# A change to a kernel

A Trainium2 kernel in Tile. Each change is traced through the code before it is run; then its result is given, and at the end why.

## The inputs

From the reference program:

~~~python
kernel_name = 'mk_gnn_preln_d1_gnn_r8_954763'
_drawn_inputs = setup_inputs
def setup_inputs(seed: int=0):
    np.random.seed(seed)
    _w = jnp.asarray
    def _rec_inputs():
        import jax
        import jax.numpy as jnp
        _gk = jax.random.key(seed)
        x = -0.000202 + 1 * jax.random.normal(jax.random.fold_in(_gk, 1), (12500, 128), jnp.float32)
        src = jax.random.randint(jax.random.fold_in(_gk, 2), (400000,), 0, 12500, jnp.int32)
        dst = jax.random.randint(jax.random.fold_in(_gk, 3), (400000,), 0, 12500, jnp.int32)
        _o = jnp.argsort(dst, stable=True)
        src = src[_o]
        dst = dst[_o]
        return (x, src, dst)
    x, src, dst = _rec_inputs()
    def _L0_gnn_setup():
        import jax, jax.numpy as jnp
        import numpy as np
        N_NODES = 6250
        N_EDGES = 100000
        DIM = 128
        BN_EPS = 1e-05
        key = jax.random.key(seed)
        ks = jax.random.split(key, 12)
        d = DIM
        s = 1.0 / np.sqrt(d)
        x = jax.random.normal(ks[0], (N_NODES, d), dtype=jnp.float32)
        edge_index = jax.random.randint(ks[1], (2, N_EDGES), 0, N_NODES, dtype=jnp.int64)
        W_msg = jax.random.uniform(ks[2], (d, d), jnp.float32, -s, s)
        b_msg = jax.random.uniform(ks[3], (d,), jnp.float32, -s, s)
        sa = 1.0 / np.sqrt(2 * d)
        W_att = jax.random.uniform(ks[4], (2 * d, 1), jnp.float32, -sa, sa)
        b_att = jax.random.uniform(ks[5], (1,), jnp.float32, -sa, sa)
        W_ih = jax.random.uniform(ks[6], (3 * d, d), jnp.float32, -s, s)
        b_ih = jax.random.uniform(ks[7], (3 * d,), jnp.float32, -s, s)
        W_hh = jax.random.uniform(ks[8], (3 * d, d), jnp.float32, -s, s)
        b_hh = jax.random.uniform(ks[9], (3 * d,), jnp.float32, -s, s)
        gamma = jnp.ones((d,), jnp.float32)
        beta = jnp.zeros((d,), jnp.float32)
        return {'x': x, 'edge_index': edge_index, 'W_msg': W_msg, 'b_msg': b_msg, 'W_att': W_att, 'b_att': b_att, 'W_ih': W_ih, 'b_ih': b_ih, 'W_hh': W_hh, 'b_hh': b_hh, 'gamma': gamma, 'beta': beta}
    _L0_gnn_all = _L0_gnn_setup()
    _L0_gnn_in = {k: v for k, v in _L0_gnn_all.items() if k in ('W_msg', 'b_msg', 'W_att', 'b_att', 'W_ih', 'b_ih', 'W_hh', 'b_hh', 'gamma', 'beta')}
    del _L0_gnn_all
    return {'x': x, 'src': src, 'dst': dst, 'L0_gnn_W_msg': _L0_gnn_in['W_msg'], 'L0_gnn_b_msg': _L0_gnn_in['b_msg'], 'L0_gnn_W_att': _L0_gnn_in['W_att'], 'L0_gnn_b_att': _L0_gnn_in['b_att'], 'L0_gnn_W_ih': _L0_gnn_in['W_ih'], 'L0_gnn_b_ih': _L0_gnn_in['b_ih'], 'L0_gnn_W_hh': _L0_gnn_in['W_hh'], 'L0_gnn_b_hh': _L0_gnn_in['b_hh'], 'L0_gnn_gamma': _L0_gnn_in['gamma'], 'L0_gnn_beta': _L0_gnn_in['beta']}
def setup_inputs(seed=0):
    import zlib
    import numpy as np
    out = dict(_drawn_inputs(seed))
    spreads = {'L0_gnn_gamma': (1.0, 0.2), 'L0_gnn_beta': (0.0, 0.1)}
    factors = {'L0_gnn_b_ih': 4.688, 'L0_gnn_b_hh': 4.889}
    for name, (base, spread) in spreads.items():
        noise = np.random.default_rng([zlib.crc32(name.encode()), seed]).standard_normal(out[name].shape)
        drawn = base * np.exp(spread * noise) if base else spread * noise
        out[name] = jnp.asarray(drawn.astype(out[name].dtype))
    for name, factor in factors.items():
        out[name] = (out[name] * factor).astype(out[name].dtype)
    return out
~~~

## The kernel

This version passes the check below.

~~~python
from contextlib import ExitStack
import concourse.bass as bass
import concourse.tile as tile
from concourse import mybir
from concourse._compat import with_exitstack
F32 = mybir.dt.float32
BF16 = mybir.dt.bfloat16
I32 = mybir.dt.int32
AF = mybir.ActivationFunctionType
OP = mybir.AluOpType
PSUM = bass.MemoryType.PSUM
DRAM = bass.MemoryType.DRAM
N = 12500
D = 128
E = 400000
P = 128
NB = -(-N // P)
NBF = N // P
REM = N - NBF * P
NCH = E // P
G = 512
NG = -(-N // G)
TW = 130
LN_EPS = 1e-5
BN_EPS = 1e-5
PER = N // NCH
XB = 44
D0 = XB * P
SL = 64
NT0 = -(-(P // PER * XB + 47) // P)
W = 96
C0 = (D0 - W // 2) // PER
T0 = C0 // P
NT = NCH // P
RT = NCH - NT * P
HH = NB // 2
NSTEP = 16
LAG = 5
K4 = 4
NC4 = -(-(NCH - C0) // K4) * K4
XAHEAD = 4
AHEAD = 8
HOT = [-13 + 7 * i // 2 for i in range(NSTEP // 2)]
CAHEAD = 2
EARLY = 80
def win0(c):
    return min(max(PER * c + 2 - W // 2, D0), N - W)
def rows(ap, offset, dims):
    return bass.AP(tensor=ap.tensor, offset=ap.offset + offset, ap=dims)
@with_exitstack
def gnn_kernel(ctx: ExitStack, tc: tile.TileContext, x, src, dst, w_msg, b_msg, w_att, b_att,
               w_ih, b_ih, w_hh, b_hh, gamma, beta, pairs, out):
    nc = tc.nc
    const = ctx.enter_context(tc.tile_pool(name="const", bufs=1))
    dram = ctx.enter_context(tc.tile_pool(name="dram", bufs=1, space=DRAM))
    table = dram.tile([N, TW], F32, name="table")
    hTd = dram.tile([P, N], F32, name="hTd")
    hnd = dram.tile([P, N], F32, name="hnd")
    lhd = dram.tile([P, XB * 2 * SL], BF16, name="lhd")
    aggd = dram.tile([N + P, D], F32, name="aggd")
    jp = const.tile([P, P], I32, name="jp")
    nc.gpsimd.iota(jp, pattern=[[1, P]], base=0, channel_multiplier=-1)
    ident = const.tile([P, P], F32, name="ident")
    nc.vector.tensor_scalar(ident, jp, 0.0, None, op0=OP.is_equal)
    iw = const.tile([P, W, 2], BF16, name="iw")
    nc.gpsimd.iota(iw, pattern=[[1, W], [0, 2]], base=0, channel_multiplier=0,
                   allow_small_or_imprecise_dtypes=True)
    ilo = const.tile([P, P, 2], BF16, name="ilo")
    nc.gpsimd.iota(ilo, pattern=[[1, P], [0, 2]], base=1, channel_multiplier=0,
                   allow_small_or_imprecise_dtypes=True)
    ihi = const.tile([P, NB, 2], BF16, name="ihi")
    nc.gpsimd.iota(ihi, pattern=[[P, NB], [0, 2]], base=0, channel_multiplier=0,
                   allow_small_or_imprecise_dtypes=True)
    wcat = const.tile([P, TW], F32, name="wcat")
    bcat = const.tile([P, TW], F32, name="bcat")
    nc.vector.memset(bcat, 0.0)
    onec = const.tile([P, 1], F32, name="onec")
    nc.vector.memset(onec, 1.0)
    epsc = const.tile([P, 1], F32, name="epsc")
    nc.vector.memset(epsc, LN_EPS)
    nc.scalar.dma_start(wcat[:, 0:D], w_msg)
    nc.scalar.dma_start(wcat[:, D:D + 1], w_att[0:D, :])
    nc.scalar.dma_start(wcat[:, D + 1:D + 2], w_att[D:2 * D, :])
    nc.scalar.dma_start(bcat[:, 0:D], rows(b_msg, 0, [[0, P], [1, D]]))
    nc.scalar.dma_start(bcat[:, D:D + 1], rows(b_att, 0, [[0, P], [1, 1]]))
    wa2 = const.tile([P, P], F32, name="wa2")
    nc.vector.tensor_copy(wa2, wcat[:, D + 1:D + 2].to_broadcast([P, P]))
    braw = const.tile([P, 6], F32, name="braw")
    gb = const.tile([P, 2], F32, name="gb")
    brz = const.tile([P, 2], F32, name="brz")
    wT = const.tile([P, 6, P], F32, name="wT")
    stats = const.tile([P, NG, 6], F32, name="stats")
    NCNT = XB // 4 + 1
    cnt = const.tile([P, NCNT], F32, name="cnt")
    okay = const.tile([1, 1], I32, name="okay")
    tab = const.tile([P, NB, TW], F32, name="tab")
    dloc = const.tile([P, NC4], BF16, name="dloc")
    sidx = const.tile([P, NCH - C0], I32, name="sidx")
    def group(g):
        return g * G, min(G, N - g * G)
    def blocks(n):
        return [(j, min(P, n - j * P)) for j in range(-(-n // P))]
    with tc.tile_pool(name="edges", bufs=1) as ep, tc.tile_pool(name="ell", bufs=4) as lp4, \
            tc.tile_pool(name="eps", bufs=2, space=PSUM) as eps, \
            tc.tile_pool(name="ln", bufs=3) as lp, \
            tc.tile_pool(name="lps", bufs=3, space=PSUM) as lps:
        smp = ep.tile([P, NT0], I32, name="smp")
        with nc.allow_non_contiguous_dma(reason="one in 128"):
            nc.sync.dma_start(smp, rows(dst, 0, [[P, P], [P * P, NT0]]))
        smf = ep.tile([P, NT0], F32, name="smf")
        nc.vector.tensor_copy(smf, smp)
        sbc = ep.tile([P, NT0 * P], F32, name="sbc")
        for t0 in range(0, NT0, 4):
            ps = eps.tile([P, 4 * P], F32, name="ps")
            n = min(4, NT0 - t0)
            for t in range(n):
                nc.tensor.matmul(ps[:, t * P:(t + 1) * P],
                                 smf[:, t0 + t:t0 + t + 1].to_broadcast([P, P]), ident,
                                 start=True, stop=True)
            nc.scalar.copy(sbc[:, t0 * P:(t0 + n) * P], ps[:, :n * P])
        pcol = ep.tile([P, XB], F32, name="pcol")
        nc.gpsimd.iota(pcol, pattern=[[P, XB]], base=0, channel_multiplier=1,
                       allow_small_or_imprecise_dtypes=True)
        ones = ep.tile([P, P], F32, name="ones")
        nc.vector.memset(ones, 1.0)
        rowf = ep.tile([P, XB], F32, name="rowf")
        rowi = ep.tile([P, XB], I32, name="rowi")
        offf = ep.tile([P, XB], F32, name="offf")
        offi = ep.tile([P, XB], I32, name="offi")
        base = ep.tile([P, XB], F32, name="base")
        nc.gpsimd.iota(base, pattern=[[P // PER, XB]], base=-16, channel_multiplier=0,
                       allow_small_or_imprecise_dtypes=True)
        nc.vector.tensor_scalar(base, base, -1.0, None, op0=OP.max)
        QS = XB // 4
        rts = {}
        def edge_rows(i):
            q = slice(i * QS, i * QS + QS)
            for b in range(q.start, q.stop):
                k0, k1 = max(32 * b - 15, 0), 32 * b + 47
                junk = lp4.tile([P, P], F32, name="junk")
                nc.vector.scalar_tensor_tensor(junk[:, :k1 - k0], sbc[:, k0:k1], pcol[:, b:b + 1],
                                               ones[:, :k1 - k0], op0=OP.is_lt, op1=OP.mult,
                                               accum_out=rowf[:, b:b + 1])
            nc.vector.tensor_add(rowf[:, q], rowf[:, q], base[:, q])
            nc.vector.tensor_scalar(rowf[:, q], rowf[:, q], 0.0, None, op0=OP.max)
            nc.vector.tensor_copy(rowi[:, q], rowf[:, q])
            for b in range(q.start, q.stop):
                rts[b] = lp4.tile([P, P], I32, name="rt", bufs=2 * QS + 2)
                nc.gpsimd.indirect_dma_start(
                    out=rts[b], out_offset=None, in_=dst.rearrange("(r c) -> r c", c=P),
                    in_offset=bass.IndirectOffsetOnAxis(ap=rowi[:, b:b + 1], axis=0))
        def offsets(i):
            q = slice(i * QS, i * QS + QS)
            for b in range(q.start, q.stop):
                junk = lp4.tile([P, P], F32, name="junk")
                nc.vector.scalar_tensor_tensor(junk, rts[b], pcol[:, b:b + 1], ones,
                                               op0=OP.is_lt, op1=OP.mult,
                                               accum_out=offf[:, b:b + 1])
            nc.vector.scalar_tensor_tensor(offf[:, q], rowf[:, q], float(P), offf[:, q],
                                           op0=OP.mult, op1=OP.add)
            nc.vector.tensor_scalar(offf[:, q], offf[:, q], float(E - SL), 2.0,
                                    op0=OP.min, op1=OP.mult)
            nc.vector.tensor_copy(offi[:, q], offf[:, q])
        stack = ep.tile([P, SL], F32, name="stack")
        nc.vector.tensor_add(stack, ident[:, 0:SL], ident[:, SL:P])
        diag = []
        for i in range(2):
            t = ep.tile([P, 4, 2, P], F32, name=f"diag{i}")
            nc.vector.memset(t, 0.0)
            diag.append(t)
        raws = {}
        def edge_slots(i):
            raws[i] = lp4.tile([P, 4, SL, 2], I32, name="raw")
            for j in range(4):
                nc.gpsimd.indirect_dma_start(
                    out=raws[i][:, j, :, :].rearrange("p s t -> p (s t)"), out_offset=None,
                    in_=pairs,
                    in_offset=bass.IndirectOffsetOnAxis(ap=offi[:, 4 * i + j:4 * i + j + 1], axis=0))
        def parts(i):
            raw, dg, b0 = raws[i], diag[i % 2], 4 * i
            hit = lp4.tile([P, 4, SL], F32, name="hit")
            nc.vector.scalar_tensor_tensor(
                hit, raw[:, :, :, 1], 0.0, pcol[:, b0:b0 + 4, None].to_broadcast([P, 4, SL]),
                op0=OP.add, op1=OP.is_equal, accum_out=cnt[:, i:i + 1])
            lo = lp4.tile([P, 4, SL], I32, name="lo")
            nc.vector.tensor_scalar(lo, raw[:, :, :, 0], P - 1, None, op0=OP.bitwise_and)
            for h in range(2):
                r = slice(h * SL, (h + 1) * SL)
                nc.vector.scalar_tensor_tensor(dg[r, :, 0, r], lo[r], 1.0, hit[r],
                                               op0=OP.add, op1=OP.mult)
                nc.vector.tensor_sub(dg[r, :, 1, r], raw[r, :, :, 0], lo[r])
            ps = eps.tile([P, 4 * P], F32, name="ps")
            for j in range(8):
                nc.tensor.matmul(ps[:, j * SL:(j + 1) * SL], dg[:, j // 2, j % 2, :], stack,
                                 start=True, stop=True)
            lh = lp4.tile([P, 4 * P], BF16, name="lhw")
            nc.scalar.copy(lh, ps)
            nc.scalar.dma_start(lhd[:, b0 * P:b0 * P + 4 * P], lh)
        nc.vector.memset(tab[:, NBF, :], 0.0)
        xts = {}
        def load_x(g):
            n0, n = group(g)
            full = n // P
            xts[g] = lp.tile([P, 4, D], F32, name="xt", bufs=XAHEAD + 2)
            nc.sync.dma_start(xts[g][:, 0:full, :],
                              x[n0:n0 + full * P, :].rearrange("(t p) d -> p t d", p=P))
            if n % P:
                nc.sync.dma_start(xts[g][:n % P, full, :], x[n0 + full * P:n0 + n, :])
        for g in range(XAHEAD):
            load_x(g)
        def table_rows(g):
            n0, n = group(g)
            bl = blocks(n)
            nb = len(bl)
            full = n // P
            if g + XAHEAD < NG:
                load_x(g + XAHEAD)
            xt = xts[g]
            mv = lp.tile([P, 4, 2], F32, name="mv")
            for j, k in bl:
                st = lp.tile([P, 6], F32, name="st")
                nc.vector.bn_stats(st[:k], xt[:k, j, :])
                nc.vector.bn_aggr(mv[:k, j, :], st[:k])
            rstd = lp.tile([P, 4, 1], F32, name="rstd")
            nmr = lp.tile([P, 4, 1], F32, name="nmr")
            for j0, j1, k in ((0, full, P), (full, nb, n % P)):
                if j0 == j1:
                    continue
                r = rstd[:k, j0:j1, :]
                nc.scalar.activation(r, mv[:k, j0:j1, 1:2], AF.Sqrt, bias=epsc[:k])
                nc.vector.reciprocal(r, r)
                nc.vector.scalar_tensor_tensor(nmr[:k, j0:j1, :], mv[:k, j0:j1, 0:1], -1.0, r,
                                               op0=OP.mult, op1=OP.mult)
            ht = lp.tile([P, 4, D], F32, name="ht")
            pt = lps.tile([P, G], F32, name="pt")
            for j, k in bl:
                nc.scalar.activation(ht[:k, j, :], xt[:k, j, :], AF.Relu,
                                     bias=nmr[:k, j, :], scale=rstd[:k, j, :])
                nc.tensor.transpose(pt[:, j * P:j * P + k], ht[:k, j, :], ident[:k, :k])
            hT = lp.tile([P, G], F32, name="hT")
            nc.scalar.copy(hT[:, :n], pt[:, :n])
            nc.sync.dma_start(hTd[:, n0:n0 + n], hT[:, :n])
            b0 = n0 // P
            for j0 in range(0, nb, 2):
                pm = lps.tile([P, 2, TW], F32, name="pm")
                for j, k in bl[j0:j0 + 2]:
                    nc.tensor.matmul(pm[:k, j - j0, :], hT[:, j * P:j * P + k], wcat,
                                     start=True, stop=True)
                ks = [k for _, k in bl[j0:j0 + 2]]
                if len(set(ks)) == 1:
                    nc.vector.tensor_add(tab[:ks[0], b0 + j0:b0 + j0 + len(ks), :],
                                         pm[:ks[0], :len(ks), :],
                                         bcat[:ks[0], None, :].to_broadcast([ks[0], len(ks), TW]))
                else:
                    for j, k in bl[j0:j0 + 2]:
                        nc.vector.tensor_add(tab[:k, b0 + j, :], pm[:k, j - j0, :], bcat[:k, :])
            nc.sync.dma_start(table[n0:n0 + full * P, :].rearrange("(t p) d -> p t d", p=P),
                              tab[:, b0:b0 + full, :])
            if n % P:
                nc.sync.dma_start(table[n0 + full * P:n0 + n, :], tab[:n % P, b0 + full, :])
        steps = [(edge_rows, 0), (edge_rows, 1), None, (offsets, 0), (edge_rows, 2), None, None,
                 (offsets, 1), (edge_rows, 3), None, None, (edge_slots, 0), (edge_slots, 1), None,
                 (offsets, 2), None, (parts, 0), (offsets, 3), (edge_slots, 2), None]
        for i in range(3, XB // 4):
            steps += [(edge_slots, i), (parts, i - 2), None] + [None] * (i % 3 == 0)
        steps += [(parts, XB // 4 - 2), (parts, XB // 4 - 1)]
        g = 0
        for s in steps:
            if s is not None:
                s[0](s[1])
            elif g < NG:
                table_rows(g)
                g += 1
        while g < NG:
            table_rows(g)
            g += 1
        w0 = ep.tile([P, NCH - C0], F32, name="w0")
        nc.gpsimd.iota(w0, pattern=[[PER, NCH - C0]], base=PER * C0 + 2 - W // 2,
                       channel_multiplier=0, allow_small_or_imprecise_dtypes=True)
        nc.vector.tensor_scalar(w0, w0, float(D0), float(N - W), op0=OP.max, op1=OP.min)
        if NC4 > NCH - C0:
            nc.vector.memset(dloc[:, NCH - C0:NC4], -1.0)
        for name, e in (("s", src), ("d", dst)):
            nt = NT - T0
            raw = ep.tile([P, nt + 1, P], I32, name="raw_e")
            nc.sync.dma_start(raw[:, 0:nt, :], rows(e, T0 * P * P, [[P, P], [P * P, nt], [1, P]]))
            nc.sync.dma_start(raw[:RT, nt, :], rows(e, NT * P * P, [[P, RT], [1, P]]))
            f = ep.tile([P, nt + 1, P], F32, name="f_e")
            nc.vector.tensor_copy(f[:, 0:nt, :], raw[:, 0:nt, :])
            nc.vector.tensor_copy(f[:RT, nt, :], raw[:RT, nt, :])
            for t0 in range(0, nt + 1, 4):
                ps = eps.tile([P, 4 * P], F32, name="ps")
                n = 0
                for t in range(t0, min(t0 + 4, nt + 1)):
                    k = P if t < nt else RT
                    nc.tensor.transpose(ps[:, n:n + k], f[:k, t, :], ident[:k, :k])
                    n += k
                c = (T0 + t0) * P - C0
                o = max(0, -c)
                cs = slice(c + o, c + n)
                if name == "s":
                    nc.vector.tensor_copy(sidx[:, cs], ps[:, o:n])
                else:
                    nc.vector.tensor_sub(dloc[:, cs], ps[:, o:n], w0[:, cs])
        ge = ep.tile([P, NCH - C0], F32, name="ge")
        dl = dloc[:, 0:NCH - C0]
        nc.vector.tensor_scalar(ge, dl, 0.0, None, op0=OP.is_ge)
        nc.vector.scalar_tensor_tensor(w0, dl, float(W), ge, op0=OP.is_lt, op1=OP.mult,
                                       accum_out=cnt[:, NCNT - 1:NCNT])
        tot = ep.tile([P, 1], F32, name="tot")
        nc.vector.tensor_reduce(tot, cnt, axis=mybir.AxisListType.X, op=OP.add)
        pc = eps.tile([P, 4 * P], F32, name="ps")
        nc.tensor.matmul(pc[0:1, 0:1], tot, onec, start=True, stop=True)
        nc.vector.tensor_copy(okay, pc[0:1, 0:1])
        wraw = ep.tile([P, 6, D], F32, name="wraw")
        nc.scalar.dma_start(wraw[:, 0:3, :], w_ih.rearrange("(g p) d -> p g d", p=P))
        nc.scalar.dma_start(wraw[:, 3:6, :], w_hh.rearrange("(g p) d -> p g d", p=P))
        with nc.allow_non_contiguous_dma(reason="a few vectors"):
            nc.scalar.dma_start(braw[:, 0:3], b_ih.rearrange("(g p) -> p g", p=P))
            nc.scalar.dma_start(braw[:, 3:6], b_hh.rearrange("(g p) -> p g", p=P))
            nc.scalar.dma_start(gb[:, 0:1], rows(gamma, 0, [[1, P], [1, 1]]))
            nc.scalar.dma_start(gb[:, 1:2], rows(beta, 0, [[1, P], [1, 1]]))
        nc.vector.tensor_add(brz, braw[:, 0:2], braw[:, 3:5])
        for i in range(6):
            t = eps.tile([P, 4 * P], F32, name="ps")
            nc.tensor.transpose(t[:, :P], wraw[:, i, :], ident)
            nc.vector.tensor_copy(wT[:, i, :], t[:, :P])
    def gru_steps(pool, psum, tag, g, agg, keep=None):
        n0, n = group(g)
        h = pool.tile([P, G], F32, name="gh")[:, :n]
        nc.sync.dma_start(h, hTd[:, n0:n0 + n])
        def gate(wi, wh):
            ps = psum.tile([P, G], F32, name="gp", tag=tag)[:, :n]
            if wh is not None:
                nc.tensor.matmul(ps, wT[:, wh, :], h, start=True, stop=wi is None)
            if wi is not None:
                nc.tensor.matmul(ps, wT[:, wi, :], agg, start=wh is None, stop=True)
            return ps
        r = pool.tile([P, G], F32, name="r")[:, :n]
        z = pool.tile([P, G], F32, name="z")[:, :n]
        nc.scalar.activation(r, gate(0, 3), AF.Sigmoid, bias=brz[:, 0:1])
        yield
        nc.vector.scalar_tensor_tensor(r, gate(None, 5), braw[:, 5:6], r, op0=OP.add, op1=OP.mult)
        yield
        nc.vector.tensor_add(r, gate(2, None), r)
        nc.scalar.activation(r, r, AF.Tanh, bias=braw[:, 2:3])
        yield
        nc.scalar.activation(z, gate(1, 4), AF.Sigmoid, bias=brz[:, 1:2])
        yield
        nc.vector.tensor_sub(h, h, r)
        nc.vector.tensor_mul(h, h, z)
        hn = h if keep is None else keep[:, n0:n0 + n]
        nc.vector.tensor_add(hn, h, r)
        nc.vector.bn_stats(stats[:, g, :], hn)
        if keep is None:
            nc.sync.dma_start(hnd[:, n0:n0 + n], hn)
    def gru(*args):
        for _ in gru_steps(*args):
            pass
    def load_rows(t, g):
        n0, n = group(g)
        full = n // P
        nc.sync.dma_start(t[:, 0:full, :],
                          x[n0:n0 + full * P, :].rearrange("(t p) d -> p t d", p=P))
        if n % P:
            nc.sync.dma_start(t[:n % P, full, :], x[n0 + full * P:n0 + n, :])
    def affine(pool):
        mv = pool.tile([P, 2], F32, name="bmv", bufs=1)
        nc.vector.bn_aggr(mv, stats)
        a = pool.tile([P, 2], F32, name="ba", bufs=1)
        nc.vector.tensor_scalar(a[:, 0:1], mv[:, 1:2], BN_EPS, None, op0=OP.add)
        nc.scalar.activation(a[:, 0:1], a[:, 0:1], AF.Sqrt)
        nc.vector.reciprocal(a[:, 0:1], a[:, 0:1])
        nc.vector.tensor_mul(a[:, 0:1], a[:, 0:1], gb[:, 0:1])
        nc.vector.tensor_mul(a[:, 1:2], mv[:, 0:1], a[:, 0:1])
        nc.vector.tensor_sub(a[:, 1:2], gb[:, 1:2], a[:, 1:2])
        return a
    def finish(psum, g, a, y, xr):
        n0, n = group(g)
        full = n // P
        if g % 3 == 2:
            nc.vector.tensor_scalar(y, y, a[:, 0:1], a[:, 1:2], op0=OP.mult, op1=OP.add)
        else:
            nc.scalar.activation(y, y, AF.Identity, bias=a[:, 1:2], scale=a[:, 0:1])
        pt = psum.tile([P, 4, P], F32, name="py")
        for j, k in blocks(n):
            nc.tensor.transpose(pt[:k, j, :], y[:, j * P:j * P + k], ident)
        nc.vector.tensor_add(xr[:, 0:full, :], pt[:, 0:full, :], xr[:, 0:full, :])
        eng = nc.sync if g % 2 else nc.scalar
        eng.dma_start(out[n0:n0 + full * P, :].rearrange("(t p) d -> p t d", p=P), xr[:, 0:full, :])
        if n % P:
            k = n % P
            nc.vector.tensor_add(xr[:k, full, :], pt[:k, full, :], xr[:k, full, :])
            eng.dma_start(out[n0 + full * P:n0 + n, :], xr[:k, full, :])
    with tc.tile_pool(name="main", bufs=1) as mp, tc.tile_pool(name="gath", bufs=16) as gp, \
            tc.tile_pool(name="gps", bufs=2, space=PSUM) as gps, \
            tc.tile_pool(name="aps", bufs=1, space=PSUM) as aps:
        def counted(hp, op, cps, mps):
            bufs = [hp.tile([P, HH, P], F32, name=f"att{i}") for i in range(3)]
            a2 = acc = agg = lh = None
            hot = {}
            cnts = {}
            nxt = (0, 0)
            off = NSTEP + LAG
            for s in range(2 * XB * NSTEP + 2 * off):
                k, t = divmod(s, NSTEP)
                b, h = divmod(k, 2)
                if b < XB:
                    if (b % 4, h, t) == (0, 0, 0):
                        hb = mp.tile([P, G], F32, name="hb")
                        nc.sync.dma_start(hb, hTd[:, b * P:b * P + G])
                        a2 = mps.tile([P, G], F32, name="a2d")
                        nc.tensor.matmul(a2, wa2, hb, start=True, stop=True)
                    o = b % 4 * P
                    for i in range(HH * t // NSTEP, HH * (t + 1) // NSTEP):
                        j = h * HH + i
                        nc.scalar.activation(bufs[k % 3][:, i, :], a2[:, o:o + P], AF.Sigmoid,
                                             bias=tab[:, j, D:D + 1])
                while nxt[0] < XB and off - CAHEAD + nxt[0] * 2 * NSTEP + HOT[nxt[1]] <= s:
                    b, i = nxt
                    if (b % 4, i) == (0, 0):
                        lh = mp.tile([P, 4, 2, SL], BF16, name="lh", bufs=2)
                        nc.sync.dma_start(lh, lhd[:, b * P:b * P + 4 * P])
                    ol = op.tile([P, 4, P, 2], BF16, name="ol")
                    oh = op.tile([P, 4, NB, 2], BF16, name="oh")
                    for o, io, j, n in ((ol, ilo, 0, P), (oh, ihi, 1, NB)):
                        nc.vector.tensor_tensor(
                            o, io[:, None, :, :].to_broadcast([P, 4, n, 2]),
                            lh[:, b % 4, j, 8 * i:8 * i + 8].rearrange("p (a o f) -> p a o f", a=4, o=1)
                            .to_broadcast([P, 4, n, 2]), op=OP.is_equal)
                    hot[b, i] = ol, oh
                    nxt = (b, i + 1) if i < NSTEP // 2 - 1 else (b + 1, 0)
                k, t = divmod(s - off + CAHEAD, NSTEP)
                b, h = divmod(k, 2)
                if 0 <= b < XB:
                    e, i = t % 2, t // 2
                    ol, oh = hot[b, i]
                    r = slice(e * SL, e * SL + SL)
                    c = cps.tile([P, 8, HH], F32, name="c", tag="ring")
                    for j in range(8):
                        u, f = divmod(j, 2)
                        nc.tensor.matmul(c[:, j, :], ol[r, u, :, f],
                                         oh[r, u, h * HH:(h + 1) * HH, f], start=True, stop=True)
                    cnts[k, t] = c
                k, t = divmod(s - off, NSTEP)
                if (k, t) in cnts:
                    c = cnts.pop((k, t))
                    d0 = t % 2 * SL + t // 2 * 8
                    av = bufs[k % 3][:, :, d0:d0 + 8]
                    nc.vector.tensor_mul(av, c.rearrange("p f s -> p s f"), av)
                k, t = divmod(s - 2 * off, NSTEP)
                b, h = divmod(k, 2)
                if b >= 0:
                    if (h, t) == (0, 0):
                        acc = mps.tile([P, P], F32, name="dacc")
                    n = NSTEP - 2 if h == 0 else NSTEP
                    u = t - NSTEP + n
                    for i in range(max(HH * u // n, 0), max(HH * (u + 1) // n, 0)):
                        j = h * HH + i
                        nc.tensor.matmul(acc, tab[:, j, 0:D], bufs[k % 3][:, i, :],
                                         start=j == 0, stop=j == NB - 1)
                    if (h, t) == (1, NSTEP - 1):
                        o = b % 4 * P
                        if o == 0:
                            agg = mp.tile([P, G], F32, name="aggc")
                        nc.vector.tensor_copy(agg[:, o:o + P], acc)
                        if o + P == G:
                            todo.append(gru_steps(mp, cps, "ring", b // 4, agg))
                yield
        fin = {}
        todo = []
        gts = {}
        def gather(c):
            gts[c] = gp.tile([P, TW], F32, name="gt")
            nc.gpsimd.indirect_dma_start(
                out=gts[c], out_offset=None, in_=table,
                in_offset=bass.IndirectOffsetOnAxis(ap=sidx[:, c - C0:c - C0 + 1], axis=0))
        def gathered(cps):
            for c in range(C0, C0 + AHEAD):
                gather(c)
            last = {}
            for c in range(C0, NCH):
                for g in range(win0(c) // G, (win0(c) + W - 1) // G + 1):
                    last[g] = c
            acc = {}
            a2, s = None, -G
            for c0 in range(C0, NCH, K4):
                cs = range(c0, min(c0 + K4, NCH))
                oh = gp.tile([P, K4 // 2, W, 2], BF16, name="oh4", bufs=2)
                nc.vector.tensor_tensor(
                    oh, iw[:, None, :, :].to_broadcast([P, K4 // 2, W, 2]),
                    dloc[:, c0 - C0:c0 - C0 + K4].rearrange("p (a o f) -> p a o f", a=K4 // 2, o=1)
                    .to_broadcast([P, K4 // 2, W, 2]), op=OP.is_equal)
                sg = gp.tile([P, K4, W], F32, name="sg", bufs=3)
                for c in cs:
                    if c + AHEAD < NCH:
                        gather(c + AHEAD)
                    v = win0(c)
                    if v + W > s + G:
                        s = v
                        n = min(G, N - s)
                        hw = mp.tile([P, G], F32, name="hw")
                        nc.sync.dma_start(hw[:, :n], hTd[:, s:s + n])
                        a2 = aps.tile([P, G], F32, name="a2g")
                        nc.tensor.matmul(a2[:, :n], wa2, hw[:, :n], start=True, stop=True)
                    nc.scalar.activation(sg[:, c - c0, :], a2[:, v - s:v - s + W], AF.Sigmoid,
                                         bias=gts[c][:, D:D + 1])
                    if c == cs[-1]:
                        m = len(cs)
                        if m == K4:
                            nc.vector.tensor_mul(
                                sg.rearrange("p (a f) w -> p a f w", f=2),
                                oh.rearrange("p a w f -> p a f w"),
                                sg.rearrange("p (a f) w -> p a f w", f=2))
                        else:
                            for i in range(m):
                                nc.vector.tensor_mul(sg[:, i, :], oh[:, i // 2, :, i % 2], sg[:, i, :])
                    yield
                for c in cs:
                    gt = gts.pop(c)
                    v = win0(c)
                    g0, g1 = v // G, (v + W - 1) // G
                    for g in range(g0, g1 + 1):
                        lo, hi = max(v, g * G), min(v + W, g * G + G)
                        first = g not in acc
                        if first:
                            acc[g] = gps.tile([P, G], F32, name="acc")
                        nc.tensor.matmul(acc[g][:, lo - g * G:hi - g * G], gt[:, 0:D],
                                         sg[:, c - c0, lo - v:hi - v], start=first,
                                         stop=last[g] == c, skip_group_check=True)
                    for g in (g0, g1) if g1 > g0 else (g0,):
                        if last[g] == c:
                            n = group(g)[1]
                            ag = mp.tile([P, G], F32, name="agg")
                            nc.vector.tensor_copy(ag[:, :n], acc[g][:, :n])
                            if fin:
                                todo.append(gru_steps(mp, fin["ps"], "gp", g, ag[:, :n], fin["hn"]))
                            else:
                                todo.append(gru_steps(mp, cps, "ring", g, ag[:, :n]))
                                fin_from[0] = g + 1
        def work():
            if todo and next(todo[0], todo) is todo:
                todo.pop(0)
        fin_from = [XB // 4]
        with tc.tile_pool(name="half", bufs=1) as hp, tc.tile_pool(name="hot", bufs=9) as op, \
                tc.tile_pool(name="cps", bufs=3, space=PSUM) as cps, \
                tc.tile_pool(name="mps", bufs=1, space=PSUM) as mps:
            na = 2 * XB * NSTEP + 2 * (NSTEP + LAG)
            nb = NCH - C0 - EARLY
            cn, gs = counted(hp, op, cps, mps), gathered(cps)
            done = 0
            for i in range(nb):
                next(gs)
                work()
                while done < na * (i + 1) // nb:
                    next(cn)
                    done += 1
            while todo:
                work()
        with tc.tile_pool(name="fin", bufs=1) as fp, tc.tile_pool(name="fps", bufs=2, space=PSUM) as fps:
            fin["hn"] = fp.tile([P, N], F32, name="hn")
            fin["ps"] = fps
            xs = fp.tile([P, NB, D], F32, name="xs")
            for g in range(fin_from[0]):
                n0, n = group(g)
                nc.sync.dma_start(fin["hn"][:, n0:n0 + n], hnd[:, n0:n0 + n])
            for g in range(NG):
                load_rows(xs[:, 4 * g:min(4 * g + 4, NB), :], g)
            for _ in gs:
                work()
            while todo:
                work()
            a = affine(fp)
            for g in range(NG):
                n0, n = group(g)
                finish(fps, g, a, fin["hn"][:, n0:n0 + n], xs[:, 4 * g:min(4 * g + 4, NB), :])
    rv = nc.values_load(okay[0:1, 0:1], min_val=0, max_val=E)
    with tc.If(rv < E):
        with tc.tile_pool(name="sl", bufs=2) as sp, \
                tc.tile_pool(name="slp", bufs=1, space=PSUM) as sps:
            zero = sp.tile([P, D], F32, name="zero", bufs=1)
            nc.vector.memset(zero, 0.0)
            for r0 in range(0, N + P, P):
                k = min(P, N + P - r0)
                nc.sync.dma_start(aggd[r0:r0 + k, :], zero[:k])
            before = sp.tile([P, P], F32, name="before", bufs=1)
            nc.vector.tensor_scalar(before, jp, 0.0, None, op0=OP.is_lt)
            dump = sp.tile([P, 1], F32, name="dump", bufs=1)
            nc.gpsimd.iota(dump, pattern=[[0, 1]], base=N, channel_multiplier=1,
                           allow_small_or_imprecise_dtypes=True)
            with tc.For_i(0, E, P) as e0:
                si = sp.tile([P, 1], I32, name="si")
                di = sp.tile([P, 1], I32, name="di")
                with nc.allow_non_contiguous_dma(reason="one index per partition"):
                    nc.sync.dma_start(si, src[bass.ds(e0, P)].rearrange("(p o) -> p o", o=1))
                    nc.sync.dma_start(di, dst[bass.ds(e0, P)].rearrange("(p o) -> p o", o=1))
                gs = sp.tile([P, TW], F32, name="gs")
                gd = sp.tile([P, TW], F32, name="gd")
                ga = sp.tile([P, D], F32, name="ga")
                for t, tab, i in ((gs, table, si), (gd, table, di), (ga, aggd, di)):
                    nc.gpsimd.indirect_dma_start(
                        out=t, out_offset=None, in_=tab,
                        in_offset=bass.IndirectOffsetOnAxis(ap=i[:, 0:1], axis=0))
                att = sp.tile([P, 1], F32, name="att")
                nc.scalar.activation(att, gs[:, D:D + 1], AF.Sigmoid, bias=gd[:, D + 1:D + 2])
                nc.vector.tensor_scalar(gs[:, 0:D], gs[:, 0:D], att, None, op0=OP.mult)
                df = sp.tile([P, 1], F32, name="df")
                nc.vector.tensor_copy(df, di)
                db = sp.tile([P, P], F32, name="db")
                nc.vector.tensor_copy(db, df.to_broadcast([P, P]))
                pd = sps.tile([P, P], F32, name="pd")
                nc.tensor.transpose(pd, db, ident)
                eq = sp.tile([P, P], F32, name="eq")
                nc.vector.tensor_scalar(eq, pd, df, None, op0=OP.is_equal)
                pm = sps.tile([P, D], F32, name="pms")
                nc.tensor.matmul(pm, eq, gs[:, 0:D], start=True, stop=True)
                nc.vector.tensor_add(ga, pm, ga)
                nf = sp.tile([P, 1], F32, name="nf")
                nc.vector.scalar_tensor_tensor(db, eq, 1.0, before, op0=OP.mult, op1=OP.mult,
                                               accum_out=nf)
                dd = sp.tile([P, 1], F32, name="ddi")
                nc.vector.tensor_scalar(nf, nf, 1.0, None, op0=OP.min)
                nc.vector.tensor_sub(dd, dump, df)
                nc.vector.tensor_mul(dd, dd, nf)
                wi = sp.tile([P, 1], I32, name="wi")
                nc.vector.tensor_add(wi, dd, df)
                nc.gpsimd.indirect_dma_start(
                    out=aggd, out_offset=bass.IndirectOffsetOnAxis(ap=wi[:, 0:1], axis=0),
                    in_=ga, in_offset=None)
        with tc.tile_pool(name="sg", bufs=2) as sp, \
                tc.tile_pool(name="sgp", bufs=1, space=PSUM) as sps:
            for g in range(NG):
                n0, n = group(g)
                at = sp.tile([P, 4, D], F32, name="at")
                pt = sps.tile([P, G], F32, name="ptr")
                for j, k in blocks(n):
                    nc.sync.dma_start(at[:k, j, :], aggd[n0 + j * P:n0 + j * P + k, :])
                    nc.tensor.transpose(pt[:, j * P:j * P + k], at[:k, j, :], ident[:k, :k])
                agg = sp.tile([P, G], F32, name="agg2")
                nc.vector.tensor_copy(agg[:, :n], pt[:, :n])
                gru(sp, sps, "gp", g, agg[:, :n])
            a = affine(sp)
            for g in range(NG):
                n0, n = group(g)
                y = sp.tile([P, G], F32, name="y")
                nc.sync.dma_start(y[:, :n], hnd[:, n0:n0 + n])
                xr = sp.tile([P, 4, D], F32, name="xr")
                load_rows(xr, g)
                finish(sps, g, a, y[:, :n], xr)
_INS = ["x", "src", "dst", "L0_gnn_W_msg", "L0_gnn_b_msg", "L0_gnn_W_att", "L0_gnn_b_att", "L0_gnn_W_ih",
        "L0_gnn_b_ih", "L0_gnn_W_hh", "L0_gnn_b_hh", "L0_gnn_gamma", "L0_gnn_beta"]
def kernel(**inputs):
    import numpy as _np
    import concourse.bacc as _bacc
    import concourse.tile as _tile
    from concourse.bass_utils import run_bass_kernel_spmd as _run
    nc = _bacc.Bacc("TRN2", target_bir_lowering=False, num_devices=1)
    arrays, args = {}, []
    for name in _INS:
        a = _np.ascontiguousarray(inputs[name])
        arrays[f"in_{name}"] = a
        args.append(nc.dram_tensor(f"in_{name}", a.shape, mybir.dt.from_np(a.dtype), kind="ExternalInput").ap())
    pairs = _np.ascontiguousarray(_np.stack([inputs["src"], inputs["dst"]], axis=-1).reshape(-1, 1))
    arrays["in_pairs"] = pairs
    args.append(nc.dram_tensor("in_pairs", pairs.shape, mybir.dt.from_np(pairs.dtype), kind="ExternalInput").ap())
    args.append(nc.dram_tensor("out_0", (N, D), F32, kind="ExternalOutput").ap())
    with _tile.TileContext(nc) as tc:
        gnn_kernel(tc, *args)
    r = _run(nc, [arrays], core_ids=[0])
    return r.results[0]["out_0"]
~~~

## The check

Each version is built for the chip and then run in the instruction-level simulator with its race detector on. The run must end, and the outputs must be finite and agree with the reference within bounds. A version can fail by a data race, a semaphore race, a deadlock, NaN or inf, wrong values, a read of memory that it has not written, or a refusal by the build. The simulator fills memory that was never written with NaN and refuses most reads of bytes that still belong to an earlier tile. Tile gives a tile its slot at its first write; tiles of one tag take their slots in the order in which the code first writes them, while other ready work may be reordered; a deadlock over slots is found when the kernel is built.

## Change 1, to the kernel above

~~~diff
--- before.py
+++ after.py
@@ -28,20 +28,22 @@
 D0 = XB * P
 SL = 64
 NT0 = -(-(P // PER * XB + 47) // P)
-W = 96
+GW = G - 92
+NS = XB // 4 + -(-(N - D0) // GW)
+W = 92
 C0 = (D0 - W // 2) // PER
 T0 = C0 // P
 NT = NCH // P
 RT = NCH - NT * P
 HH = NB // 2
-NSTEP = 16
-LAG = 5
+NSTEP = 8
+LAG = 2
 K4 = 4
 NC4 = -(-(NCH - C0) // K4) * K4
 XAHEAD = 4
 AHEAD = 8
-HOT = [-13 + 7 * i // 2 for i in range(NSTEP // 2)]
-CAHEAD = 2
+HOT = [(-13 + 7 * i // 2) // 2 for i in range(NSTEP)]
+CAHEAD = 1
 EARLY = 80
 def win0(c):
     return min(max(PER * c + 2 - W // 2, D0), N - W)
@@ -89,7 +91,7 @@
     gb = const.tile([P, 2], F32, name="gb")
     brz = const.tile([P, 2], F32, name="brz")
     wT = const.tile([P, 6, P], F32, name="wT")
-    stats = const.tile([P, NG, 6], F32, name="stats")
+    stats = const.tile([P, NS, 6], F32, name="stats")
     NCNT = XB // 4 + 1
     cnt = const.tile([P, NCNT], F32, name="cnt")
     okay = const.tile([1, 1], I32, name="okay")
@@ -98,6 +100,11 @@
     sidx = const.tile([P, NCH - C0], I32, name="sidx")
     def group(g):
         return g * G, min(G, N - g * G)
+    def span(g):
+        if g < XB // 4:
+            return group(g)
+        n0 = D0 + (g - XB // 4) * GW
+        return n0, min(GW, N - n0)
     def blocks(n):
         return [(j, min(P, n - j * P)) for j in range(-(-n // P))]
     with tc.tile_pool(name="edges", bufs=1) as ep, tc.tile_pool(name="ell", bufs=4) as lp4, \
@@ -326,7 +333,7 @@
             nc.tensor.transpose(t[:, :P], wraw[:, i, :], ident)
             nc.vector.tensor_copy(wT[:, i, :], t[:, :P])
     def gru_steps(pool, psum, tag, g, agg, keep=None):
-        n0, n = group(g)
+        n0, n = span(g)
         h = pool.tile([P, G], F32, name="gh")[:, :n]
         nc.sync.dma_start(h, hTd[:, n0:n0 + n])
         def gate(wi, wh):
@@ -393,7 +400,7 @@
             nc.vector.tensor_add(xr[:k, full, :], pt[:k, full, :], xr[:k, full, :])
             eng.dma_start(out[n0 + full * P:n0 + n, :], xr[:k, full, :])
     with tc.tile_pool(name="main", bufs=1) as mp, tc.tile_pool(name="gath", bufs=16) as gp, \
-            tc.tile_pool(name="gps", bufs=2, space=PSUM) as gps, \
+            tc.tile_pool(name="gps", bufs=1, space=PSUM) as gps, \
             tc.tile_pool(name="aps", bufs=1, space=PSUM) as aps:
         def counted(hp, op, cps, mps):
             bufs = [hp.tile([P, HH, P], F32, name=f"att{i}") for i in range(3)]
@@ -429,31 +436,32 @@
                             lh[:, b % 4, j, 8 * i:8 * i + 8].rearrange("p (a o f) -> p a o f", a=4, o=1)
                             .to_broadcast([P, 4, n, 2]), op=OP.is_equal)
                     hot[b, i] = ol, oh
-                    nxt = (b, i + 1) if i < NSTEP // 2 - 1 else (b + 1, 0)
+                    nxt = (b, i + 1) if i < NSTEP - 1 else (b + 1, 0)
                 k, t = divmod(s - off + CAHEAD, NSTEP)
                 b, h = divmod(k, 2)
                 if 0 <= b < XB:
-                    e, i = t % 2, t // 2
-                    ol, oh = hot[b, i]
-                    r = slice(e * SL, e * SL + SL)
-                    c = cps.tile([P, 8, HH], F32, name="c", tag="ring")
-                    for j in range(8):
-                        u, f = divmod(j, 2)
-                        nc.tensor.matmul(c[:, j, :], ol[r, u, :, f],
-                                         oh[r, u, h * HH:(h + 1) * HH, f], start=True, stop=True)
-                    cnts[k, t] = c
+                    ol, oh = hot[b, t]
+                    for e in range(2):
+                        r = slice(e * SL, e * SL + SL)
+                        c = cps.tile([P, 8, HH], F32, name="c", tag="ring")
+                        for j in range(8):
+                            u, f = divmod(j, 2)
+                            nc.tensor.matmul(c[:, j, :], ol[r, u, :, f],
+                                             oh[r, u, h * HH:(h + 1) * HH, f], start=True, stop=True)
+                        cnts[k, t, e] = c
                 k, t = divmod(s - off, NSTEP)
-                if (k, t) in cnts:
-                    c = cnts.pop((k, t))
-                    d0 = t % 2 * SL + t // 2 * 8
-                    av = bufs[k % 3][:, :, d0:d0 + 8]
-                    nc.vector.tensor_mul(av, c.rearrange("p f s -> p s f"), av)
+                for e in range(2):
+                    if (k, t, e) in cnts:
+                        c = cnts.pop((k, t, e))
+                        d0 = e * SL + t * 8
+                        av = bufs[k % 3][:, :, d0:d0 + 8]
+                        nc.vector.tensor_mul(av, c.rearrange("p f s -> p s f"), av)
                 k, t = divmod(s - 2 * off, NSTEP)
                 b, h = divmod(k, 2)
                 if b >= 0:
                     if (h, t) == (0, 0):
                         acc = mps.tile([P, P], F32, name="dacc")
-                    n = NSTEP - 2 if h == 0 else NSTEP
+                    n = NSTEP - 1 if h == 0 else NSTEP
                     u = t - NSTEP + n
                     for i in range(max(HH * u // n, 0), max(HH * (u + 1) // n, 0)):
                         j = h * HH + i
@@ -478,11 +486,8 @@
         def gathered(cps):
             for c in range(C0, C0 + AHEAD):
                 gather(c)
-            last = {}
-            for c in range(C0, NCH):
-                for g in range(win0(c) // G, (win0(c) + W - 1) // G + 1):
-                    last[g] = c
-            acc = {}
+            home = {c: min((win0(c) - D0) // GW, NS - XB // 4 - 1) for c in range(C0, NCH)}
+            acc = before = None
             a2, s = None, -G
             for c0 in range(C0, NCH, K4):
                 cs = range(c0, min(c0 + K4, NCH))
@@ -519,31 +524,33 @@
                 for c in cs:
                     gt = gts.pop(c)
                     v = win0(c)
-                    g0, g1 = v // G, (v + W - 1) // G
-                    for g in range(g0, g1 + 1):
-                        lo, hi = max(v, g * G), min(v + W, g * G + G)
-                        first = g not in acc
-                        if first:
-                            acc[g] = gps.tile([P, G], F32, name="acc")
-                        nc.tensor.matmul(acc[g][:, lo - g * G:hi - g * G], gt[:, 0:D],
-                                         sg[:, c - c0, lo - v:hi - v], start=first,
-                                         stop=last[g] == c, skip_group_check=True)
-                    for g in (g0, g1) if g1 > g0 else (g0,):
-                        if last[g] == c:
-                            n = group(g)[1]
-                            ag = mp.tile([P, G], F32, name="agg")
-                            nc.vector.tensor_copy(ag[:, :n], acc[g][:, :n])
-                            if fin:
-                                todo.append(gru_steps(mp, fin["ps"], "gp", g, ag[:, :n], fin["hn"]))
-                            else:
-                                todo.append(gru_steps(mp, cps, "ring", g, ag[:, :n]))
-                                fin_from[0] = g + 1
+                    g = home[c]
+                    o = v - D0 - g * GW
+                    first, end = g != home.get(c - 1), g != home.get(c + 1)
+                    if first:
+                        acc = gps.tile([P, G], F32, name="acc")
+                    nc.tensor.matmul(acc[:, o:o + W], gt[:, 0:D], sg[:, c - c0, :],
+                                     start=first, stop=end, skip_group_check=True)
+                    if end:
+                        m = o + W
+                        ag = mp.tile([P, G], F32, name="agg", bufs=2)
+                        nc.vector.tensor_copy(ag[:, :m], acc[:, :m])
+                        if before is not None:
+                            nc.vector.tensor_add(ag[:, :G - GW], ag[:, :G - GW], before[:, GW:])
+                        before = ag
+                        g += XB // 4
+                        n = span(g)[1]
+                        if fin:
+                            todo.append(gru_steps(mp, fin["ps"], "gp", g, ag[:, :n], fin["hn"]))
+                        else:
+                            todo.append(gru_steps(mp, cps, "ring", g, ag[:, :n]))
+                            fin_from[0] = g + 1
         def work():
             if todo and next(todo[0], todo) is todo:
                 todo.pop(0)
         fin_from = [XB // 4]
         with tc.tile_pool(name="half", bufs=1) as hp, tc.tile_pool(name="hot", bufs=9) as op, \
-                tc.tile_pool(name="cps", bufs=3, space=PSUM) as cps, \
+                tc.tile_pool(name="cps", bufs=4, space=PSUM) as cps, \
                 tc.tile_pool(name="mps", bufs=1, space=PSUM) as mps:
             na = 2 * XB * NSTEP + 2 * (NSTEP + LAG)
             nb = NCH - C0 - EARLY
@@ -562,7 +569,7 @@
             fin["ps"] = fps
             xs = fp.tile([P, NB, D], F32, name="xs")
             for g in range(fin_from[0]):
-                n0, n = group(g)
+                n0, n = span(g)
                 nc.sync.dma_start(fin["hn"][:, n0:n0 + n], hnd[:, n0:n0 + n])
             for g in range(NG):
                 load_rows(xs[:, 4 * g:min(4 * g + 4, NB), :], g)
@@ -629,8 +636,8 @@
                     in_=ga, in_offset=None)
         with tc.tile_pool(name="sg", bufs=2) as sp, \
                 tc.tile_pool(name="sgp", bufs=1, space=PSUM) as sps:
-            for g in range(NG):
-                n0, n = group(g)
+            for g in range(NS):
+                n0, n = span(g)
                 at = sp.tile([P, 4, D], F32, name="at")
                 pt = sps.tile([P, G], F32, name="ptr")
                 for j, k in blocks(n):
~~~

### Trace

1. Hunks in the diff's order.
 - Constants: `GW = G - 92`, `NS`, `W = 92`, `NSTEP = 8`, `LAG = 2`, an eight-entry `HOT`, `CAHEAD = 1`.
 - `stats` gets `NS` slots, and `span(g)` is new.
 - `gru_steps` takes `span`.
 - `gps` falls to one buffer.
 - `counted` makes two ring tiles `c` per step, keyed `(k, t, e)`, with a new accumulation ramp.
 - `gathered` replaces the `last`/`acc` dictionaries with `home`, one `acc`, and a carry from `before`; `agg` gets two buffers.
 - `cps` rises to four buffers.
 - The reload of `hnd` and the slow path use `span`.

2. Constants. D0 = 5632, PER = 4 and N - W = 12408. C0 = (5632 - 46)//4 = 1396, T0 = 10. GW = 420, and 6868/420 rounds up to 17, so NS = 28. Span 11 is (5632, 420), and span 27 is (12352, 148). The spans cover 5632 to 12500 without a gap, and spans 0 to 10 are the old groups. `stats` therefore has all 28 slots written, one by each GRU.

3. Does the hot-tile schedule lead its use? HOT evaluates to -7, -5, -3, -2, 0, 2, 4, 5. Tile (b, i) is written at offset HOT[i] and first used at offset i relative to `off - CAHEAD + 16b`. Every HOT[i] is at most i, and the while loop stands before the matmuls, so each key exists. The last use is at 8 + i. With nine buffers, (b+1, i) reuses the slot of (b, i-1), freed at 7 + i, and is written at 16 + HOT[i]: 11 against 8 for i = 1, 21 against 14 for i = 7. That rotation closes.

4. The `att` buffers rotate by k % 3. Half k is filled at 8k to 8k+7, multiplied at 8k+10 to 8k+17, and read by TensorE at 8k+20 to 8k+27. Half k+3 starts filling the same buffer at 8k+24. Column group i is read near 8k+20+8i/49 (up to one step later for h = 0) and rewritten near 8k+24+8i/49. Every read precedes its overwrite in trace order, so Tile sees an ordinary WAR. For h = 0, n = 7 and u runs from -1 to 6; the `max(..., 0)` gives an empty first range and 49 columns in all. na = 704 + 20 = 724, and the last step maps to k = 87, t = 7, so the accumulation finishes.

5. Can the four ring slots lock? Two `c` tiles wait for their multiply while two more are written; a GRU gate may take a slot between. A fifth claimant then waits on the multiply of an older `c`. That multiply needs only the older matmuls and an `att` buffer already filled, not the newer tile. No cycle appears. Banks: `gps` 1, `aps` 1, `cps` 4 (8*49*4 = 1568 bytes, one bank), `a2d` and `dacc` 2, making eight, the number the Trainium skill gives per partition. In the `fin` phase they are 1 + 1 + 2 (`gp`) + 2 (`py`).

6. SBUF space, since `agg` grew, padded to 32 bytes: const 69344; `gath` 8704 + 1472 + 4416 = 14592; `main` 18432; `half` 75264; `hot` 18432 + 14112 = 32544. The total is 210176 bytes. The skill gives about 208 KiB usable, so it fits with about 2,700 bytes left. `fin` is smaller.

7. The single `acc`. `home` changes only upward. For span g = 0 the chunks are 1396 to 1523: win0 is clamped to 5632 up to c = 1419, then is 4c - 44. The largest o is 4*(1523 - 1419) = 416, and c = 1524 gives 420, hence g = 1, o = 0. Matmuls write `acc[:, o:o + W]`, up to column 508, inside one bank. `start` on the first chunk clears the bits of the whole bank, and later columns overwrite where their bits are clear, as the skill describes for `has_written`. Windows advance by four columns, so columns 0 to 507 are all written. With one buffer the next `start` waits on the copy, which closes the accumulator itself.

8. Now the carry. At c = 1523, `m = o + W` = 416 + 92 = 508, and `nc.vector.tensor_copy(ag[:, :m], acc[:, :m])` writes columns 0 to 507 of a 512-column tile. `before` is None, then `before = ag`. Do any other lines write columns 508 to 511 of this tile? The only other write is the add to `ag[:, :G - GW]`, columns 0 to 91. No memset of `agg` exists.

9. At c = 1628, span g = 1 ends: o = 4*(1628 - 1419) - 420 = 416, m = 508 again. Then comes `nc.vector.tensor_add(ag[:, :G - GW], ag[:, :G - GW], before[:, GW:])`. G - GW = 92 and `before[:, GW:]` is columns 420 to 511. Columns 508, 509, 510 and 511 of span 0's tile were never written. Could some start give o = 420 and fill them? All of 4c - 44, 5632 and 420 are multiples of four, and o must be below 420, so 416 is the maximum. The gap is there in every non-last span, on every schedule and for every input.

10. What lies in those bytes? `main` is allocated after the `edges`, `ell` and `ln` pools closed, so the slot probably overlies bytes of earlier tiles; the simulator refuses such a read. If nothing had touched them they are NaN. The result would spoil columns 88 to 91 of span 1's aggregate, then its GRU and, through `bn_aggr`, all outputs. The read itself comes first. It happens in the main loop: 1628 - 1396 = 232 chunks in, well before the 1649 of the `half` phase.

11. Remaining places. With two `agg` buffers the third tile waits for the first one's GRU and carry; spans are about 105 chunks apart and `work` advances a GRU every chunk, so no lock shows. In the last span o reaches 6776 - 6720 = 56, m = 148 = n, which agrees. `hnd` is written and reloaded by `span`, and `fin_from[0] = g + 1` uses the shifted g. The slow path's 420-row span makes four blocks, within `at`.

12. Weighing. Schedules, space, banks and the ring close. The carry reads four columns more than the copy writes, certain on every run. The forecast is a refused read of bytes not written by that tile; NaN in the outputs is the less likely form of the same fault.

Verdict before the run: it reads memory that it has not written, or goes out of bounds (chance of passing: 4 in 100).

### Result

The version read memory that it had not written, or went out of bounds.

~~~text
RuntimeError: Attempt to read data for sbuf tensor agg_4619 (id: 734) accessed memory that's potentially conflicting with
  - diag0_150 (line 175, id: 37)
~~~

## Trying a fix

Steps 8 to 10 found it: `agg_4619` is the tile that `before[:, GW:]` reads, and `diag0_150` is the earlier tile still owning bytes in that slot. A repair must end the carry at the copy's column 508, so its width is W - PER = 88.

~~~diff
--- before.py
+++ after.py
@@ -537,5 +537,6 @@
                         nc.vector.tensor_copy(ag[:, :m], acc[:, :m])
                         if before is not None:
-                            nc.vector.tensor_add(ag[:, :G - GW], ag[:, :G - GW], before[:, GW:])
+                            nc.vector.tensor_add(ag[:, :W - PER], ag[:, :W - PER],
+                                                 before[:, GW:GW + W - PER])
                         before = ag
                         g += XB // 4
~~~

The carry now reads columns 420 to 507, exactly those copied, since every span but the last ends at o = 416. No window reaches column 508, so the omitted four columns hold no contribution. No tile, slot or bank changes, and the last span writes 148 columns, above 88. The remaining risk is a later fault in the new spans, ring or final phase, which the early stop hid; the recounted schedules and ranges show none. Chance of passing: 90 in 100.

The patched version passed the check.

The run confirms that the narrower carry passes the whole check; the patched version was not run on a chip. It cures the fault: the read now ends where the copy ends, and only columns without a sum are left out. The "must" before the run was too strict: writing zeros to columns 508 to 511 before the wider carry would also remove the unwritten read. No overlap and no part of the change is given up, and the code shows no other place to mend. The slow path is not shown to have run, so its hunk is not proven.

## Why change 1 failed

The deciding rule is the checker's, from the stated check: the simulator refuses most reads of bytes that a tile has not written and that still belong to an earlier tile. The column counts are the code's. Before the change nothing was carried: each GRU queued by `gathered` took `ag[:, :n]`, the same `n` columns that the copy had written.

By the code, a chip would be harmed too (not run), unless the words left there were zeros: at each of the 16 carries stale words would enter four nodes' aggregates, 64 nodes in all, and, through `bn_stats` and `affine`, the normalisation.

The trace in hindsight. Steps 8 and 9 decided it, and they hold. Recounted and agreeing: NS = 28, the `HOT` list, the 724 steps, eight PSUM banks, 210176 bytes of SBUF, c = 1523 and 1628, and the last span's 148 columns.

Step 10's "probably overlies bytes of earlier tiles" was a guess about placement, and the result settles it: the bytes conflict with an earlier tile's. The patched version's pass settles, for the check, the doubts on ring slots, hot tiles, `att` rotation and space, since it keeps those lines.

To carry over. When a change carries the tail of one tile into the next, compare the columns that the copy wrote, from the last real window start, with the columns that the carry reads. A slice open to the tile's end takes the allocated width rather than the written one.
